# A change to a kernel

A Trainium2 kernel in raw Bass. Each change is traced through the code before it is run; then its result is given, and at the end why.

## The inputs

From the reference program:

~~~python
kernel_name = 'mk_flamingo_gated_d2_seqx_r4_0b75fa'
~~~

The reference program's inputs, by name, type and shape:

~~~text
x: float32 [2, 1024, 256]
ctx_1024: float32 [2, 77, 256]
mask_BxSxS2_bk1: bool [2, 1024, 77]
mask_BxS2_bk1: bool [2, 77]
g_xattn: float32 [2]
g_ffn: float32 [2]
L0_xattn_wq: float32 [16, 256, 64]
L0_xattn_bq: float32 [16, 64]
L0_xattn_wk: float32 [16, 256, 64]
L0_xattn_bk: float32 [16, 64]
L0_xattn_wv: float32 [16, 256, 64]
L0_xattn_bv: float32 [16, 64]
L0_xattn_wo: float32 [1024, 256]
L0_xattn_bo: float32 [256]
L0_ffn_cn_w1: float32 [256, 256]
L0_ffn_cn_b1: float32 [256]
L0_ffn_cn_w2: float32 [256, 128]
L0_ffn_cn_b2: float32 [128]
L0_ffn_cn_w3: float32 [128, 64]
L0_ffn_cn_b3: float32 [64]
L0_ffn_cn_w4: float32 [64, 1]
L0_ffn_cn_b4: float32 [1]
L0_ffn_gc_w1: float32 [256, 128]
L0_ffn_gc_b1: float32 [128]
L0_ffn_gc_w2: float32 [128, 64]
L0_ffn_gc_b2: float32 [64]
L0_ffn_gc_w3: float32 [64, 1]
L0_ffn_gc_b3: float32 [1]
L0_ffn_adaptive_range: float32 [1]
L1_xattn_Wq: float32 [256, 256]
L1_xattn_Wk: float32 [256, 256]
L1_xattn_Wv: float32 [256, 256]
L1_xattn_Wo: float32 [256, 256]
L1_ffn_w_router: float32 [256, 8]
L1_ffn_w1: float32 [8, 256, 512]
L1_ffn_w3: float32 [8, 256, 512]
L1_ffn_w2: float32 [8, 512, 256]
L1_ffn_ws1: float32 [256, 512]
L1_ffn_ws3: float32 [256, 512]
L1_ffn_ws2: float32 [512, 256]
~~~

## The kernel

This version passes the check below. Parts that the changes do not touch are left out, as marked.

~~~python
from contextlib import ExitStack
import concourse.bass as bass
from concourse import mybir
P = 128
B, S, D = 2, 1024, 256
T = B * S // P
TB = T // B
KD = D // P
NK = 77
H = 16
DK = 64
HD = D // H
# ... lines 13 to 30 left out
NE = 8
F = 512
FC = F // P
# ... lines 34 to 37 left out
DOUBLES = (2 * B * S - NE * (2 * P - 1) + 2 * P - 1) // (2 * P)
ONE = 2 * DOUBLES
LEFT = SLOTS - ONE
WHOLE = (2 * B * S - NE * (P - 1) + P - 1) // P - ONE
ROUNDS = DOUBLES - 1
MIXED = LEFT - WHOLE
MIXED0 = MIXED - ROUNDS
EARLY = 4
LEAD = WHOLE + MIXED0
# ... lines 47 to 74 left out
    last = min(c * P + P, HK) - 1
    return c * P // NK, last // NK - c * P // NK + 1
class Chain:
# ... lines 78 to 88 left out
    def enter(self, turn, each):
        self.at = self.n + (self.base if isinstance(self.base, int) else 0)
# ... lines 91 to 94 left out
def after(eng, sem, value):
    if not isinstance(value, int) or value > 0:
# ... lines 97 to 101 left out
def build(nc, x, ctxT, maskT, mask1, consts, small, wk0, wv0, wq0T, wo0, bo0, cw1, cw2, cw3, cw4,
          gw1, gw2, gw3, wq1, wk1, wv1, wo1, wr, w1, w3, w2, ws1, ws3, ws2, out, dbg=None):
    st = ExitStack()
    with st:
        def sb(name, cols, dt=F32, rows=P):
            return st.enter_context(nc.sbuf_tensor(name, [rows] + (cols if isinstance(cols, list) else [cols]), dt))
        def sem(name):
            return st.enter_context(nc.semaphore(name))
        ps = st.enter_context(nc.psum_tensor("ps", [P, 8, 512], F32))
# ... lines 111 to 202 left out
        wb = cut(late, 0, [2, KD, F])
        up_of_part = [None, cut(late, 2048, [2, KD, F]), cut(late, 4096, [2, KD, F]),
# ... lines 205 to 211 left out
        yo = [cut(masks, 1600 + 256 * p, [D]) for p in range(4)]
# ... lines 213 to 233 left out
        to = [masks[:, 2624 + k:2625 + k].bitcast(U32) for k in range(4)]
        to2 = [masks[:, 2632 + k:2633 + k].bitcast(U32) for k in range(4)]
# ... lines 236 to 244 left out
        s_h s_sil s_hs s_y s_res r_exp h_ld h_ua h_uv h_w2 d_ld d_lw d_tx d_xt d_h d_sil d_hh d_y d_yc d_to d_meta e_ld0 e_ld1 e_tx e_xt e_h e_sil e_hh e_th e_hTa e_hTv e_y e_yc e_pick e_meta e_to e_to2 e_add st_out""".split()
# ... lines 246 to 248 left out
        def slot_of(s):
            if is_mixed(s):
                return ONE + WHOLE + ROUNDS + s - EARLY
            return ONE + (s if s < EARLY else s - MIXED0)
        def adds(n):
            return 16 * (n + sum(is_mixed(s) for s in range(n)))
# ... lines 255 to 260 left out
        def _(sp):
            sp.dma_start(ctx[:], ctxT).then_inc(q["ld_ctx"], 16)
            def weights(dst, src, n, name):
# ... lines 264 to 271 left out
            weights(wk_s, wk0, 0, "ld_k0")
            weights(wk_s, wk0, 1, "ld_k1")
            weights(wv_s, wv0, 0, "ld_v0")
            sp.dma_start(wq_s[:, 0:4, :], wq_rows[:, 0:4, :]).then_inc(q["ld_q"], 16)
            tiles(0, 2, "ld_x0")
            weights(wv_s, wv0, 1, "ld_v1")
# ... lines 278 to 321 left out
                sp.wait_ge(q["s_res"], 2 * o + 2)
                t = GROUPS[o]
                sp.dma_start(out[t * P:(t + 4) * P, :].rearrange("(t p) d -> p t d", p=P),
                             xs[:, t:t + 4, :]).then_inc(q["st_out"], 16)
            for o in range(NG - 2):
                store(o)
            sp.wait_ge(q["r_scat0"], T * 16)
            sp.wait_ge(q["r_scat1"], T * 16)
            def load(s):
                after(sp, q["e_tx"], s - 1)
                after(sp, q["e_meta"], s - 1)
                sp.dma_start(xg[s % 2], rows_in[slot_of(s) * P:slot_of(s) * P + P, :]).then_inc(q[f"e_ld{s % 2}"], 16)
            def up_weights(e, to_w, signal):
                for w, src in enumerate((w1, w3)):
                    sp.dma_start(to_w[:, w, :, :], src[bass.ds(e, 1), :, :].rearrange("a (k p) n -> p (a k) n", p=P)
                                 ).then_inc(q[signal], 16)
            def part_weights(slot, sig, free):
                sp.wait_ge(q[sig], free)
                e = sp.value_load(sei[PART:PART + 1, bass.ds(slot, 1)], min_val=0, max_val=NE - 1)
                up_weights(e, up_of_part[1], "h_ld")
            def round_rows(j):
                sp.wait_ge(q["e_tx"], LEAD + j)
                sp.wait_ge(q["e_meta"], LEAD + j)
                sp.dma_start(xg[0], rows_in[bass.ds((ONE + WHOLE + j) * P, P), :]).then_inc(q["e_ld0"], 16)
            def pair_rows(j):
                for u in range(2):
                    sp.dma_start(xg2[u], rows_in[bass.ds((2 * j + u) * P, P), :]).then_inc(q["d_ld"], 16)
            def pair_weights(j):
# ... lines 350 to 358 stand in the diff
                pair_rows(j)
            load(0)
            load(1)
            load(2)
            load(3)
            store(NG - 2)
            store(NG - 1)
            load(4)
            sp.wait_ge(q["r_exp"], 1)
            part_weights(slot_of(EARLY), "s_y", 2 * NG)
            load(5)
            pair_rows(0)
            pair_weights(0)
            load(6)
            load(7)
            part_weights(ONE + WHOLE, "e_h", 2 * (EARLY + 1))
            sp.wait_ge(q["e_tx"], LEAD - 1)
            sp.wait_ge(q["e_meta"], LEAD - 1)
            sp.dma_start(xg[0], rows_in[(ONE + WHOLE) * P:(ONE + WHOLE + 1) * P, :]).then_inc(q["e_ld0"], 16)
            for j in range(1, ROUNDS):
                next_pair(j)
# ... lines 380 to 387 stand in the diff
            pool.dma_start(par[:], small).then_inc(q["ld_par"], 16)
            pool.dma_start(con[:], consts).then_inc(q["ld_con"], 16)
            pool.dma_start(mask_u8[:], maskT).then_inc(q["ld_mask"], 16)
            pool.dma_start(mrow_u8[:], mask1).then_inc(q["ld_mask"], 16)
            nc.gpsimd.memset(va.rearrange("p b c h e -> p (b c h e)"), 0.0).then_inc(q["va_fill"], 1)
            nc.gpsimd.memset(mhalf[:], -0.5).then_inc(q["pool_seq"], 1)
            pool.wait_ge(q["ld_con"], 16)
            nc.gpsimd.tensor_copy(id_bf, ident[0:NK, 0:NK]).then_inc(q["mask_done"], 1)
            pool.wait_ge(q["ld_mask"], 32)
            nc.gpsimd.tensor_scalar(mlhs[:], mask_u8[:], BIG, -BIG, ALU.mult, ALU.add).then_inc(q["mask_done"], 1)
            pool.wait_ge(q["su_shift"], 2)
            for j in (6, 7):
                nc.gpsimd.tensor_tensor(wq_s[:, j, :], wq_s[:, j, :], shift[:, j:j + 1].to_broadcast([P, D]),
                                        ALU.add).then_inc(q["su_w2"], 1)
            pool.wait_ge(q["pool_seq"], 1)
            def reciprocal_roots(n):
                a, z = NORMS[n]
                pool.wait_ge(q["var_done"], n + 1)
                nc.gpsimd.tensor_tensor(quarters(rstd[:])[:, :, a:z, :], quarters(vare[:])[:, :, a:z, :],
                                        quarters(mhalf[:])[:, :, a:z, :], ALU.pow).then_inc(q["rstd_done"], 1)
            def update(n):
                g, c = ffn_group(n), tt[n % 2]
                pool.wait_ge(q["f_a4"], n + 1)
                pool.wait_ge(q["f_upd"], n + 4)
                x0, x1 = st_x[:, 0, g, :], st_x[:, 1, g, :]
                nc.gpsimd.tensor_tensor(u0, c, x1, ALU.mult).then_inc(q["f_prod"], 1)
                nc.gpsimd.tensor_tensor(u1, c, x0, ALU.mult).then_inc(q["f_prod"], 1)
                pool.wait_ge(q["f_prod"], 2 * (n - 9))
                nc.gpsimd.tensor_tensor(x0, x0, u0, ALU.add).then_inc(q["f_sum"], 1)
                pool.wait_ge(q["f_sum"], n - 9)
                nc.gpsimd.tensor_tensor(x1, x1, u1, ALU.subtract).then_inc(q["f_upd"], 1)
            for n in range(7):
                reciprocal_roots(n)
            update(10)
            update(11)
            for n in range(7, len(NORMS)):
                reciprocal_roots(n)
            pool.wait_ge(q["r_zero"], 16 * SLOTS)
            pool.wait_ge(q["r_row"], 1)
            for k in range(2):
                pool.wait_ge(q["r_pos"], k + 1)
                for t in range(T):
                    after(pool, q[f"r_scat{t % 2}"], 16 * (T // 2 * k + t // 2))
                    pool.indirect_dma_start(rows_in[:, :], bass.IndirectOffsetOnAxis(ap=idx[k][:, t:t + 1], axis=0),
                                            trow[:, t, :], None).then_inc(q[f"r_scat{t % 2}"], 16)
            def accumulate(index, rows):
                pool.indirect_dma_start(out[:, :], bass.IndirectOffsetOnAxis(ap=index, axis=0),
                                        rows, None, compute_op=ALU.add).then_inc(q["e_add"], 16)
            pool.wait_ge(q["st_out"], 16 * (NG + 1))
            pool.drain()
            def by_choice(buf, done):
                accumulate(to[buf][:, 0:1], yo[buf])
                pool.wait_ge(q["e_add"], done + 16)
                accumulate(to2[buf][:, 0:1], yo[buf])
            for n in range(LEAD):
                pool.wait_ge(q["e_yc"], n + 1)
                after(pool, q["e_add"], adds(n))
                if is_mixed(n):
# ... lines 446 to 468 stand in the diff
                return nc.tensor.matmul(o, l, r, start=start, stop=stop, **kw)
            def tr(o, i, rows=P):
                return nc.tensor.transpose(o, i, ident[0:rows, 0:rows])
            pe.wait_ge(q["warm_done"], 1)
            for n in range(4):
                mm(ps[:, 7, 0:2 * P], warm[:, 0:P], warm)
            def project(w, n):
                for j in range(4 * n, 4 * n + 4):
                    u = j // 3
                    o = ps[:, 3 * w + u, PW * (j - 3 * u):PW * (j - 3 * u) + PW]
                    for k in range(KD):
                        last = mm(o, (wk_s, wv_s)[w][:, k, P * j:P * j + P], ctx[:, k, :], k == 0, k == KD - 1)
                    if j % 3 == 2 or j == PAIRS - 1:
                        last.then_inc(q["su_mm"], 1)
            pe.wait_ge(q["ld_ctx"], 16)
            pe.wait_ge(q["ld_k0"], 16)
            project(0, 0)
            pe.wait_ge(q["ld_k1"], 16)
            project(0, 1)
            pe.wait_ge(q["ld_v0"], 16)
            project(1, 0)
            pe.wait_ge(q["mask_done"], 2)
            pe.wait_ge(q["su_kv"], 1)
            for t in range(T):
                last = mm(ps[:, (6, 7, 0)[t // 6], NK * (t % 6):NK * (t % 6) + NK],
                          mlhs[:, t // TB, P * (t % TB):P * (t % TB) + P], id_bf)
                if t % 6 == 5 or t == T - 1:
                    last.then_inc(q["n_seed_mm"], 1)
# ... lines 497 to 505 left out
            def unit(n):
# ... lines 507 to 511 left out
                for j in range(j0, j1):
                    for r in range(2):
                        rows = slice(64 * r, 64 * r + 64)
                        last = mm(ps[:, UNIT_BANKS[n][r], PW * (j - j0):PW * (j - j0) + PW],
# ... lines 516 to 537 left out
            def turn_out(g):
# ... lines 539 to 542 left out
                elif g - 4 in TURNS_ACT:
# ... lines 544 to 551 left out
            def su1(w):
                pe.wait_ge(q["ld_l1"], 160)
                pe.wait_ge(q["f_a4"], 2 * w + 3)
                if w == 0:
                    for m in range(2):
                        for k in range(KD):
                            last = mm(ps[:, 7, PW * m:PW * m + PW], wk1s[:, k, P * m:P * m + P], ctx[:, k, :],
                                      k == 0, k == KD - 1)
                else:
                    for b in range(B):
                        for k in range(KD):
                            last = mm(ps[0:NK, 7, D * b:D * b + D], ctx[:, k, NK * b:NK * b + NK], wv1s[:, k, :],
# ... lines 564 to 577 left out
            def scores0(i, k, seeded=True):
# ... lines 579 to 581 left out
                for u, (a, z) in enumerate(UNITS):
# ... lines 583 to 585 left out
                    else:
                        mm(ps[:, u, 0:n], mlhs[:, p, 0:P], spread(id_bf, 1, [NK, z - a, NK]), True, True)
                    for m in range(KD):
                        last = mm(ps[:, u, 0:n], xnT[p][:, m, :], gk[:, p, m, NK * a:NK * z], False, m == KD - 1,
                                  skip_group_check=True)
                    last.then_inc(q["n_sc"], 1)
            def pv0(i, k, groups=(0, 1, 2)):
# ... lines 593 to 596 left out
                for j in groups:
                    pe.wait_ge(q["n_pt"], 3 * t + j + 1)
                    for c in range(*PTG[j]):
                        last = mm(ps[:, 6 + p, 0:D], pt[p][:, c, :], vo[:, p, c, :], c == 0, c == KC - 1)
# ... lines 601 to 641 left out
            def net1(n, o):
                g = ffn_group(n)
                pe.wait_ge(q["f_upd"], n + 1)
                for m in range(KD):
                    last = mm(ps[:, 4 * (n % 2) + o, :], fw1[:, m, P * o:P * o + P], st_x[:, m, g, :],
                              m == 0, m == KD - 1)
                last.then_inc(q["f_l1"], 1)
            def net2(n):
                pe.wait_ge(q["f_a1"], 2 * n + 2)
                for m in range(KD):
                    last = mm(ps[:, 4 * (n % 2) + 2, :], fw2[:, m, :], h1[n % 2][:, m, :], m == 0, m == KD - 1)
                last.then_inc(q["f_l2"], 1)
            def net3(p):
                pe.wait_ge(q["f_a2"], 2 * p + 2)
                after(pe, q["f_a4"], 2 * p)
                mm(ps[0:64, 3, :], fw3[:], h2[0])
                mm(ps[64:P, 3, :], fw3[:], h2[1]).then_inc(q["f_l3"], 1)
            def net4(p):
# ... lines 660 to 662 left out
                for k in range(2):
                    rows = slice(64 * k, 64 * k + 64)
                    mm(ps[:, 7 - 4 * k, :], fw4[rows], h3[p % 2][rows, :]).then_inc(q["f_l4"], 1)
# ... lines 666 to 694 left out
            def pooled(l, r, o, n):
                pe.wait_ge(q["f_gact"] if n else q["f_gcx"], n if n else 1)
                for m in range(len(l)):
                    last = mm(o, l[m], r[m], m == 0, m == len(l) - 1)
# ... lines 699 to 727 left out
            def keep_warm(n, bank):
                for _ in range(n):
                    mm(ps[:, bank, :], fw1[:, 0, 0:P], fw1[:].rearrange("p k n -> p (k n)"))
# ... lines 731 to 745 left out
            def queries(i, k, x=True, a=True):
                n = 2 * i + k
                pe.wait_ge(q["a_xt"], n + 1)
                if x:
                    for o in range(2):
                        for m in range(KD):
                            last = mm(ps[:, 7, P * o:P * o + P], wq1s[:, m, P * o:P * o + P], xa[:, m, :],
                                      m == 0, m == KD - 1)
                if a:
                    for m in range(KD):
                        last = mm(ps[:, 7, D:2 * D], xa[:, KD + m, :], wo1s[:, m, :], m == 0, m == KD - 1)
                last.then_inc(q["a_qm"], 1)
            def scores1(i, k, seeded=True):
# ... lines 759 to 761 left out
                for m in range(2):
                    for r in range(4):
# ... lines 764 to 766 left out
                        last = mm(ps[:, r, PW * m:PW * m + PW], qT[p][rows, m, :], kb1[rows, p, m, :],
# ... lines 768 to 770 left out
            def pv1(i, k):
# ... lines 772 to 774 left out
                for c in range(KC):
# ... lines 776 to 778 left out
                    last = mm(ps[:, 6, 17 * h0:17 * (h0 + n)], pt[p][:, c, :], va[:, p, c, 0:n, :],
# ... lines 780 to 794 left out
            for b in range(B):
                last = mm(ps[:, 4, NK * b:NK * b + NK], ones_bf[0:1, :], mrow[b])
# ... lines 797 to 800 left out
            for r in range(4):
                last = mm(ps[:, r, 0:4 * NK], ones_bf[0:1, :], spread(mrow[0], 1, [1, 4, NK]))
# ... lines 803 to 844 left out
            def logits():
                pe.wait_ge(q["r_ev"], 2 * NG)
                for m in range(KD):
                    for o in range(NG):
                        last = mm(ps[32 * o:32 * o + 32, 6, :], wrs[:, m, :], xT[o][:, m, :], m == 0, m == KD - 1)
# ... lines 850 to 867 left out
            def s_up(o, f, parts_of=range(2)):
                n = 4 * o + f
                after(pe, q["s_hs"], n - 2)
                for w in parts_of:
                    for m in range(KD):
                        last = mm(ps[:, 2 * (n % 3) + w, :], sw13[:, w, m, P * f:P * f + P],
                                  xT[o][:, m, :], m == 0, m == KD - 1)
                    last.then_inc(q["s_h"], 1)
            def s_down(o, u, js=range(2)):
                pe.wait_ge(q["s_hs"], 4 * o + 4)
                after(pe, q["s_res"], 2 * o + u - 1)
                for j in js:
                    for f in range(FC):
                        at = P * (2 * u + j)
                        last = mm(ps[:, 6 + u, D * j:D * j + D], hs[o % 2][:, f, at:at + P], sw2[:, f, :],
# ... lines 883 to 903 left out
            mm(ps[:, 7, 0:T * NE], up_bf[:], rhs, True, True, skip_group_check=True)
            for t in range(1, T + 1):
                last = mm(ps[:, 7, t * NE:(T + 1) * NE], ones_bf[:], rhs[:, 0:(T + 1 - t) * NE], False, True,
# ... lines 907 to 939 left out
            def up_parts(e, w, m):
                return [up_of(e, w, m)] + [u[:, w, m, :] for u in up_of_part[1:]]
            def down_parts(e, f):
                return [down_of(e, f)] + [d[:, f, :] for d in down_of_part[1:]]
            def parts_there(k):
                pe.wait_ge(q["h_ld"], 32 * k + 32)
                pe.wait_ge(q["h_ua"], 2 * k + 2)
                pe.wait_ge(q["h_uv"], 2 * k + 2)
            def quarters_mm(o, left, weights, start, stop):
                for h, w in enumerate(weights):
                    rows = slice(PART * h, PART * h + PART)
                    last = mm(o[rows, :], left[:, rows], w, start, stop)
                return last
            def e_up(i, k, slots=()):
# ... lines 954 to 960 left out
                for w in range(2):
                    o = ps[:, 2 * p + w, :]
                    for m in range(KD):
                        if is_mixed(s):
                            last = quarters_mm(o, xgT[p][:, m, :], up_parts(e, w, m), m == 0, m == KD - 1)
                        else:
                            last = mm(o, xgT[p][:, m, :], up_of(e, w, m), m == 0, m == KD - 1)
                    last.then_inc(q["e_h"], 1)
                    if w == 0:
                        experts = [expert_of(n) for n in slots]
                return experts
# ... lines 972 to 978 left out
                        last = tr(ps[:, 5 + u, P * f:P * f + P], hh[k % 2][:, P * (2 * u + f):P * (2 * u + f) + P])
                    last.then_inc(q["e_th"], 1)
            def e_down(s, e):
                pe.wait_ge(q["e_hTa"], s + 1)
                pe.wait_ge(q["e_hTv"], s + 1)
                if is_mixed(s):
                    pe.wait_ge(q["h_w2"], (PARTS - 1) * (s - EARLY + 1))
                after(pe, q["e_yc"], s)
                for f in range(FC):
                    if is_mixed(s):
                        last = quarters_mm(ps[:, 7, 0:D], hT[s % 2][:, f, :], down_parts(e, f), f == 0, f == FC - 1)
                    else:
                        last = mm(ps[:, 7, 0:D], hT[s % 2][:, f, :], down_of(e, f), f == 0, f == FC - 1)
                last.then_inc(q["e_y"], 1)
            def e_step(n, slots=()):
                e, *rest = e_up(n // 2, n % 2, (slot_of(n - 2),) + slots)
                e_hidden_t(n // 2, n % 2 - 1)
                e_trans(n // 2, n % 2 + 1)
                if n == LEAD - 1:
                    pair_trans(0)
                e_down(n - 2, e)
                return rest
            def pair_trans(j):
                pe.wait_ge(q["d_ld"], 32 * j + 32)
                after(pe, q["d_hh"], 4 * j)
                after(pe, q["d_xt"], j)
                for u in range(2):
                    for m in range(KD):
# ... lines 1007 to 1015 stand in the diff
                    elif f < 2:
                        pe.wait_ge(q["e_hh"], LEAD + j + 1)
                    elif isinstance(j, int) and j == 0:
                        pe.wait_ge(q["e_hh"], LEAD)
                    else:
# ... lines 1021 to 1033 stand in the diff
                    for n, f in enumerate(PAIR_ORDER):
                        if u == 0:
                            pe.wait_ge(q["d_hh"], 4 * j + max(n + 1, 2))
                        last = mm(ps[:, 2 + u, 0:D], hT2[:, f, P * u:P * u + P],
                                  down_of(e, f), n == 0, n == FC - 1)
                    last.then_inc(q["d_y"], 1)
            def mixed_trans(j):
                pe.wait_ge(q["e_ld0"], 16 * (LEAD // 2) + 16 + 16 * j)
                pe.wait_ge(q["e_xt"], LEAD + j)
                for m in range(KD):
                    last = tr(ps[:, 4, P * m:P * m + P], xg[0][:, P * m:P * m + P])
                last.then_inc(q["e_tx"], 1)
            def mixed_up(j, e):
                pe.wait_ge(q["e_xt"], LEAD + j + 1)
                parts_there(MIXED0 + j)
                pe.wait_ge(q["d_xt"], j + 1)
                for w in range(2):
                    if isinstance(j, int) and j == 0:
                        pe.wait_ge(q["e_hh"], LEAD - 1)
                    else:
                        pe.wait_ge(q["d_hh"], 4 * j + w - 1)
                    for m in range(KD):
                        last = quarters_mm(ps[:, w, :], xgT[0][:, m, :], up_parts(e, w, m), m == 0, m == KD - 1)
                    last.then_inc(q["e_h"], 1)
            def mixed_hidden_t(j):
                pe.wait_ge(q["e_hh"], LEAD + j + 1)
                pe.wait_ge(q["e_hTa"], LEAD + j)
                pe.wait_ge(q["e_hTv"], LEAD + j)
                for u in range(2):
                    for f in range(2):
                        last = tr(ps[:, 5 + u, P * f:P * f + P], hh[0][:, P * (2 * u + f):P * (2 * u + f) + P])
                    last.then_inc(q["e_th"], 1)
            def mixed_down(j, e):
                pe.wait_ge(q["e_hTa"], LEAD + j + 1)
                pe.wait_ge(q["e_hTv"], LEAD + j + 1)
                pe.wait_ge(q["h_w2"], (PARTS - 1) * (MIXED0 + 1) + (PARTS - 1) * j)
                pe.wait_ge(q["e_yc"], LEAD + j)
                for f in range(FC):
                    last = quarters_mm(ps[:, 7, 0:D], hT[0][:, f, :], down_parts(e, f), f == 0, f == FC - 1)
                last.then_inc(q["e_y"], 1)
            def round_rest(j, e2, e1, e_next):
                mixed_hidden_t(j)
                pair_down(j, e2, (0,))
                mixed_trans(j + 1)
                pair_trans(j + 1)
                pair_down(j, e2, (1,))
                mixed_down(j, e1)
                mixed_up(j + 1, e_next)
            def round_(j):
                round_rest(j, *pair_up(j, (2 * j, ONE + WHOLE + j, ONE + WHOLE + j + 1)))
            pe.wait_ge(q["s_hs"], 4 * NG - 1)
            s_down(NG - 1, 0)
            e_trans(0, 0)
            s_down(NG - 1, 1, (0,))
            e_trans(0, 1)
            s_down(NG - 1, 1, (1,))
            pe.wait_ge(q["ld_w13"], 32 * NE)
            pe.wait_ge(q["ld_w2"], 16 * NE)
            e_up(0, 0)
            e_trans(0, 2)
            e_up(0, 1)
            e_hidden_t(0, 0)
            for n in range(2, LEAD - 1):
                e_step(n)
            e1, e8 = e_step(LEAD - 1, (ONE + WHOLE, slot_of(LEAD - 2)))
            mixed_up(0, e1)
            e_down(LEAD - 2, e8)
            e_hidden_t(0, LEAD - 1)
            e2, e1, e_next, e9 = pair_up(0, (0, ONE + WHOLE, ONE + WHOLE + 1, slot_of(LEAD - 1)))
            e_down(LEAD - 1, e9)
# ... lines 1104 to 1116 stand in the diff
            def copy(o, i):
                return nc.scalar.activation(o, i, ACT.Copy)
            act.wait_ge(q["ld_par"], 16)
            nc.scalar.activation(gate[:], par[:, V_GX:V_GX + 4], ACT.Tanh).then_inc(q["gate_done"], 1)
            def shifted(j0, j1):
                for j in range(j0, j1):
                    nc.scalar.activation(wq_s[:, j, :], wq_s[:, j, :], ACT.Identity,
                                         bias=shift[:, j:j + 1]).then_inc(q["su_w"], 1)
            act.wait_ge(q["ld_q"], 16)
            for j in range(4):
                last = nc.scalar.activation(cut(middle, D * j, [D]), wq_s[:, j, :], ACT.Copy, accum_out=wsum[:, j:j + 1])
            last.then_inc(q["su_wsum"], 1)
            act.wait_ge(q["su_shift"], 1)
            shifted(0, 4)
            for n in range(3):
                act.wait_ge(q["n_seed_mm"], n + 1)
                t0, t1 = 6 * n, min(6 * n + 6, T)
                copy(seed0[:, t0:t1, :].rearrange("p t k -> p (t k)"),
                     ps[:, (6, 7, 0)[n], 0:NK * (t1 - t0)]).then_inc(q["n_seeds"], 1)
            act.wait_ge(q["su_shift"], 2)
            shifted(4, 6)
            def even_rows(n):
                act.wait_ge(q["su_pa"], n + 1)
                copy(heads_rows(n, 0), unit_bank(n, 0)).then_inc(q["su_ea"], 1)
            def turned_out(g):
                b, c0 = TURNS[g][0], 2 * TURNS[g][1]
                act.wait_ge(q["su_turn"], g + 1)
                if c0 + 2 < KC:
                    ins = nc.scalar.activation(vo[:, b, c0:c0 + 2, :], turned(g), ACT.Copy, scale=gate[:, 0:1])
# ... lines 1146 to 1387 left out
            def e_xt(i, k):
                s = 2 * i + k
                act.wait_ge(q["e_tx"], s + 1)
                after(act, q["e_h"], 2 * (s - 1))
# ... lines 1392 to 1397 left out
            def e_silu(i, k):
                s = 2 * i + k
                act.wait_ge(q["e_h"], 2 * s + 1)
# ... lines 1401 to 1404 left out
            def down_copy(h, slot):
                e = part_expert(h, slot)
                copy(down_of_part[h].rearrange("p f d -> p (f d)"),
                     w2s[:, bass.ds(e, 1), :, :].rearrange("p a f d -> p (a f d)")).then_inc(q["h_w2"], 1)
            def up_copy(e, w):
                copy(up_of_part[2][:, w, :, :].rearrange("p k n -> p (k n)"),
# ... lines 1411 to 1421 left out
            def pair_silu(j, turns=range(FC)):
                for n in turns:
                    f = PAIR_ORDER[n]
                    act.wait_ge(q["d_h"], 4 * j + n + 1)
                    if not isinstance(j, int) or j > 0:
                        act.wait_ge(q["d_hh"], 4 * j - 3 + n)
                    nc.scalar.activation(sil2[f], ps[:, f, 0:2 * P], ACT.Silu).then_inc(q["d_sil"], 1)
            def mixed_silu(j):
                act.wait_ge(q["e_h"], 2 * LEAD + 1 + 2 * j)
                act.wait_ge(q["e_hh"], LEAD + j)
                nc.scalar.activation(sil[0], ps[:, 0, :], ACT.Silu).then_inc(q["e_sil"], 1)
            def mixed_ht(j):
                act.wait_ge(q["e_th"], 2 * LEAD + 1 + 2 * j)
                act.wait_ge(q["e_y"], LEAD + j)
                copy(hT[0][:, 0:2, :].rearrange("p f t -> p (f t)"), ps[:, 5, 0:2 * P]).then_inc(q["e_hTa"], 1)
            def mixed_xt(j):
                act.wait_ge(q["e_tx"], LEAD + 1 + j)
                act.wait_ge(q["e_h"], 2 * LEAD + 2 * j)
                copy(xgT[0].rearrange("p k t -> p (k t)"), ps[:, 4, 0:D]).then_inc(q["e_xt"], 1)
            def round_rest(j, downs_free):
                slot = ONE + WHOLE + j
                pair_silu(j, (0,))
                act.wait_ge(q["e_h"], 2 * LEAD + 2 * j + 2)
                e = part_expert(2, slot + 1)
                up_copy(e, 0)
                pair_silu(j, (1,))
                up_copy(e, 1)
                pair_silu(j, (2,))
                act.wait_ge(q["e_y"], downs_free)
                down_copy(1, slot)
                pair_silu(j, (3,))
                down_copy(2, slot)
                mixed_ht(j)
                down_copy(3, slot)
                mixed_xt(j + 1)
                pair_xt(j + 1)
            def round_(j):
                mixed_silu(j)
                round_rest(j, LEAD + j)
            e_xt(0, 0)
            e_xt(0, 1)
            e_silu(0, 0)
            e_xt(0, 2)
            e_silu(0, 1)
            e_ht(0, 0)
            act.wait_ge(q["r_exp"], 1)
            for n in range(2, LEAD):
                e_step(n)
                if n == EARLY - 2:
                    act.wait_ge(q["s_h"], 2 * FC * NG)
                    e = part_expert(2, slot_of(EARLY))
                    for w in range(2):
                        up_copy(e, w)
                if EARLY - 1 <= n < EARLY + 2:
                    down_copy(n - EARLY + 2, slot_of(EARLY))
                if n == EARLY + 2:
                    act.wait_ge(q["e_h"], 2 * (EARLY + 1))
                    e = part_expert(2, ONE + WHOLE)
                    for w in range(2):
                        up_copy(e, w)
            mixed_silu(0)
            e_ht(0, LEAD - 1)
# ... lines 1484 to 1498 stand in the diff
        def _(dve):
            v = nc.vector
            seq = Chain(dve, q["dve_seq"])
            def norm_stats(tile):
                seq.mark(v.bn_stats(stats[:, tile, :], xs[:, tile, :]))
            def norm(o, tile):
                return v.tensor_scalar(o, xs[:, tile, :], mv[:, tile, 0:1], rstd[:, tile:tile + 1]
                                       if isinstance(tile, int) else rstd[:, bass.ds(tile, 1)],
                                       ALU.subtract, ALU.mult)
            def variances(n):
                a, z = NORMS[n]
                seq.sync()
                for b in range(B):
                    for t in range(TB * b + 2 * a, TB * b + 2 * z):
                        seq.mark(v.bn_aggr(mv[:, t, :], stats[:, t, :]))
                seq.sync()
                v.tensor_scalar(quarters(vare[:])[:, :, a:z, :], quarters(mv[:, :, 1])[:, :, a:z, :], EPS, None,
                                ALU.add).then_inc(q["var_done"], 1)
            v.memset(warm, 0.0).then_inc(q["warm_done"], 1)
            v.memset(vo[64:P, :, KC - 1, :], 0.0).then_inc(q["vo_fill"], 1)
            v.memset(wrs[:], 0.0).then_inc(q["vo_fill"], 1)
            seq.mark(v.memset(spare, 0.0))
            seq.mark(v.memset(ones_bf[:], 1.0))
            seq.mark(v.memset(den[:], 0.0))
            for p in range(2):
                seq.mark(v.memset(pt[p][:, KC - 1, :], 0.0))
            seq.sync()
            for p in range(2):
# ... lines 1527 to 1845 left out
            def slots():
# ... lines 1847 to 1932 left out
            slots()
# ... lines 1934 to 1953 left out
            def meta_of(slot, turn_n, rows, ready, each=1, mixed=False):
                meta = slot_meta[:, bass.ds(slot, 1), :].rearrange("p a n -> p (a n)")
                token, nowhere = rows[:, D:D + 1], con[:, C_SP:C_SP + 1]
                if mixed:
# ... lines 1958 to 1960 left out
                    v.scalar_tensor_tensor(meta[:, 0:1], rows[:, D + 3:D + 4], sexp[:, bass.ds(slot, 1)], far_row,
                                           ALU.is_equal, ALU.mult)
                v.scalar_tensor_tensor(meta[:, 1:2], rows[:, D + 3:D + 4], sexp[:, bass.ds(slot, 1)],
                                       rows[:, D + 2:D + 3], ALU.is_equal, ALU.mult).then_inc(q["e_pick"], 1)
                if mixed:
                    dve.wait_ge(q["e_pick"], turn_n + 1)
                    v.tensor_tensor(meta[:, 2:3], token, meta[:, 0:1], ALU.subtract)
                    v.tensor_tensor(meta[:, 0:1], meta[:, 0:1], nowhere, ALU.add)
                else:
                    v.tensor_copy(meta[:, 0:1], token)
                dve.wait_ge(q["e_pick"], turn_n + 1)
                v.tensor_tensor(meta[:, 1:2], meta[:, 1:2], rows[:, D + 1:D + 2], ALU.add).then_inc(q[ready], each)
            def e_meta(i, k):
                s = 2 * i + k
                dve.wait_ge(q[f"e_ld{k}"], 16 * (i + 1))
                meta_of(slot_of(s), s + sum(is_mixed(n) for n in range(s)), xg[k], "e_meta", mixed=is_mixed(s))
            def metas(j, mixed=True):
# ... lines 1978 to 1980 left out
                if mixed:
                    dve.wait_ge(q["e_ld0"], 16 * (LEAD // 2) + 16 + 16 * j)
                    meta_of(ONE + WHOLE + j, LEAD + MIXED0 + 2 + 4 * j, xg[0], "e_meta", mixed=True)
# ... lines 1984 to 1989 left out
            def e_hh(i, k):
                s = 2 * i + k
                dve.wait_ge(q["e_h"], 2 * s + 2)
# ... lines 1993 to 1995 left out
            def to_rows(slot, buf, mixed):
                meta = slot_meta[:, bass.ds(slot, 1), :].rearrange("p a n -> p (a n)")
                if mixed:
                    v.tensor_copy(to2[buf], meta[:, 2:3]).then_inc(q["e_to2"], 1)
                v.tensor_copy(to[buf], meta[:, 0:1]).then_inc(q["e_to"], 1)
                return meta
            def e_y(s):
                after(dve, q["e_add"], adds(max(0, s - 3)))
                meta = to_rows(slot_of(s), s % 4, is_mixed(s))
                dve.wait_ge(q["e_y"], s + 1)
                dve.wait_ge(q["e_to"], s + 1)
                if is_mixed(s):
                    dve.wait_ge(q["e_to2"], s + 1 - EARLY)
                v.tensor_scalar(yo[s % 4], ps[:, 7, 0:D], meta[:, 1:2], None, ALU.mult).then_inc(q["e_yc"], 1)
            def e_step(n):
                e_ht(n // 2, n % 2 - 1)
                e_hh(n // 2, n % 2)
                if n + 2 < LEAD:
                    e_meta(n // 2 + 1, n % 2)
                e_y(n - 2)
            def pair_hh(j, turns=range(FC)):
                for n in turns:
                    f = PAIR_ORDER[n]
                    dve.wait_ge(q["d_h"], 4 * j + n + 1)
                    dve.wait_ge(q["d_sil"], 4 * j + n + 1)
                    after(dve, q["d_y"], 2 * j)
                    v.tensor_tensor(hT2[:, f, :], sil2[f], ps[:, f, 2 * P:4 * P], ALU.mult).then_inc(q["d_hh"], 1)
            def pair_yo(j, us=range(2)):
# ... lines 2024 to 2037 stand in the diff
                dve.wait_ge(q["e_th"], 2 * LEAD + 2 * j)
                v.tensor_tensor(hh[0], sil[0], ps[:, 1, :], ALU.mult).then_inc(q["e_hh"], 1)
            def mixed_ht(j):
                dve.wait_ge(q["e_th"], 2 * LEAD + 2 + 2 * j)
                dve.wait_ge(q["e_y"], LEAD + j)
                v.tensor_copy(hT[0][:, 2:4, :].rearrange("p f t -> p (f t)"), ps[:, 6, 0:2 * P]).then_inc(q["e_hTv"], 1)
            def mixed_y(j, buf):
                dve.wait_ge(q["e_add"], 64 * j + (adds(LEAD) - 64))
                meta = to_rows(ONE + WHOLE + j, buf, True)
                dve.wait_ge(q["e_y"], LEAD + j + 1)
                dve.wait_ge(q["e_to"], LEAD + j + 1)
                dve.wait_ge(q["e_to2"], MIXED0 + 1 + j)
                v.tensor_scalar(yo[buf], ps[:, 7, 0:D], meta[:, 1:2], None, ALU.mult).then_inc(q["e_yc"], 1)
            def part_expert(slot):
                return dve.value_load(sei[PART * 3:PART * 3 + 1, bass.ds(slot, 1)], min_val=0, max_val=NE - 1)
            def up_copy(e, w):
                v.tensor_copy(up_of_part[3][:, w, :, :].rearrange("p k n -> p (k n)"),
                              w13[:, bass.ds(e, 1), w, :, :].rearrange("p a k n -> p (a k n)")).then_inc(q["h_uv"], 1)
            def pair_hidden(j):
                pair_hh(j, (0,))
                dve.wait_ge(q["e_h"], 2 * LEAD + 2 * j + 2)
                e = part_expert(ONE + WHOLE + j + 1)
                up_copy(e, 0)
                pair_hh(j, (1,))
                up_copy(e, 1)
                pair_hh(j, (2, 3))
            def round_(j, buf):
                mixed_y(j - 1, 1 - buf)
                mixed_hh(j)
                pair_hidden(j)
                mixed_ht(j)
# ... lines 2069 to 2073 left out
            e_meta(1, 0)
            e_ht(0, 0)
            e_hh(0, 1)
            e_meta(1, 1)
            for n in range(2, LEAD):
                e_step(n)
                if n == EARLY - 2:
                    dve.wait_ge(q["st_out"], 16 * (NG + 1))
                    e = part_expert(slot_of(EARLY))
                    for w in range(2):
                        up_copy(e, w)
                if n == EARLY + 2:
                    dve.wait_ge(q["e_h"], 2 * (EARLY + 1))
                    e = part_expert(ONE + WHOLE)
                    for w in range(2):
                        up_copy(e, w)
            metas(0)
            mixed_hh(0)
            e_y(LEAD - 2)
            e_ht(0, LEAD - 1)
            pair_hidden(0)
            e_y(LEAD - 1)
            mixed_ht(0)
            metas(1)
            pair_yo(0)
            dve.wait_ge(q["e_add"], adds(LEAD - 1))
            with dve.Fori(0, (ROUNDS - 2) // 2) as i:
                round_(2 * i + 1, 1)
                round_(2 * i + 2, 0)
# ... lines 2103 to 2112 stand in the diff
            pair_yo(ROUNDS)
def kernel(**inputs):
    import numpy as np
    import concourse.bacc as bacc
    from concourse.bass_utils import run_bass_kernel_spmd as run
    a = {k: np.asarray(v) for k, v in inputs.items()}
    con = np.zeros((P, C_N), np.float32)
    row = np.arange(P)
    con[:, C_ID:C_ID + P] = np.eye(P)
    con[:, C_UP:C_UP + P] = row[:, None] < row[None, :]
    con[:, C_BD:C_BD + 8] = row[:, None] // HD == np.arange(8)[None, :]
    for c in range(KC):
        h0, n = heads_of(c)
        for j in range(n):
            con[:, C_IN + 3 * c + j] = (c * P + row) // NK == h0 + j
    con[:, C_RE:C_RE + NE] = NE - np.arange(NE)
    con[:, C_TH:C_TH + T] = P * np.arange(T)
    con[:, C_SL:C_SL + SLOTS] = np.arange(SLOTS)
    con[:, C_SG] = np.where(row < 64, 1.0, -1.0)
    con[:, C_TK:C_TK + T + 1] = row[:, None] + P * np.arange(T + 1)
    small = np.zeros((P, V_N), np.float32)
    small[:, V_GX:V_GX + 2] = a["g_xattn"]
    small[:, V_GF:V_GF + 2] = a["g_ffn"]
    small[:, V_AR] = a["L0_ffn_adaptive_range"]
    small[:, V_GB3] = a["L0_ffn_gc_b3"]
    small[:, V_CB4] = a["L0_ffn_cn_b4"]
    small[:, V_CB1:V_CB1 + 2] = a["L0_ffn_cn_b1"].reshape(2, P).T
    small[:, V_CB2] = a["L0_ffn_cn_b2"]
    small[:64, V_CB3] = a["L0_ffn_cn_b3"]
# ... lines 2142 to 2169 left out
    out = nc.dram_tensor("out_rows", (B * S + P, D), F32, kind="ExternalOutput").ap()
# ... lines 2171 to 2173 left out
~~~

## The check

Each version is built for the chip and then run in the instruction-level simulator with its race detector on. The run must end, and the outputs must be finite and agree with the reference within bounds. A version can fail by a data race, a semaphore race, a deadlock, NaN or inf, wrong values, a read of memory that it has not written, or a refusal by the build. The simulator fills memory that was never written with NaN and refuses most reads of bytes that still belong to an earlier tile.

## Change 1, to the kernel above

~~~diff
--- before.py
+++ after.py
@@ -350,9 +350,14 @@
                 e = sp.value_load(sei[0:1, bass.ds(2 * j, 1)], min_val=0, max_val=NE - 1)
                 if isinstance(j, int) and j == 0:
                     sp.wait_ge(q["s_h"], 2 * FC * NG)
+                elif isinstance(j, int) and j == ROUNDS:
+                    sp.wait_ge(q["e_h"], 2 * LEAD + 2 * ROUNDS)
                 else:
                     sp.wait_ge(q["d_h"], 4 * j)
-                up_weights(e, wb, "d_lw")
+                if isinstance(j, int) and j == ROUNDS:
+                    up_weights(e, up_of_part[1], "h_ld")
+                else:
+                    up_weights(e, wb, "d_lw")
             def next_pair(j):
                 sp.wait_ge(q["d_tx"], j)
                 sp.wait_ge(q["d_meta"], 4 * j)
@@ -380,8 +385,8 @@
                 round_rows(j)
                 part_weights(ONE + WHOLE + j, "e_h", 2 * LEAD + 2 * j)
                 pair_weights(j)
+            pair_weights(ROUNDS)
             next_pair(ROUNDS)
-            pair_weights(ROUNDS)
             sp.wait_ge(q["e_add"], adds(LEAD) + 64 * ROUNDS + 32)
         @block.gpsimd
         def _(pool):
@@ -446,23 +451,27 @@
                     by_choice(n % 4, adds(n))
                 else:
                     accumulate(to[n % 4][:, 0:1], yo[n % 4])
-            def pair(j, done):
-                pool.drain()
+            def pair(j, done, bufs=(2, 3)):
                 pool.wait_ge(q["e_add"], done)
                 for u in range(2):
                     pool.wait_ge(q["d_yc"], 2 * j + u + 1)
                     pool.wait_ge(q["d_to"], 2 * j + u + 1)
-                    accumulate(to[2 + u][:, 0:1], yo[2 + u])
+                    accumulate(to[bufs[u]][:, 0:1], yo[bufs[u]])
             def mixed(j, done):
                 pool.wait_ge(q["e_yc"], LEAD + j + 1)
                 pool.wait_ge(q["e_add"], done)
                 by_choice(j % 2, done)
             for j in range(ROUNDS - 1):
+                pool.drain()
                 pair(j, adds(LEAD) + 64 * j)
                 mixed(j, adds(LEAD) + 64 * j + 32)
-            mixed(ROUNDS - 1, adds(LEAD) + 64 * (ROUNDS - 1))
+            last = (ROUNDS - 1) % 2
+            pool.wait_ge(q["e_yc"], LEAD + ROUNDS)
+            accumulate(to2[last][:, 0:1], yo[last])
+            pool.wait_ge(q["e_add"], adds(LEAD) + 64 * (ROUNDS - 1) + 16)
+            accumulate(to[last][:, 0:1], yo[last])
             pair(ROUNDS - 1, adds(LEAD) + 64 * (ROUNDS - 1) + 32)
-            pair(ROUNDS, adds(LEAD) + 64 * ROUNDS)
+            pair(ROUNDS, adds(LEAD) + 64 * ROUNDS, (ROUNDS % 2, (ROUNDS - 1) % 2))
         @block.tensor
         def _(pe):
             def mm(o, l, r, start=True, stop=True, **kw):
@@ -1007,9 +1016,12 @@
                         at = D * u + P * m
                         last = tr(ps[:, 1, at:at + P], xg2[u][:, P * m:P * m + P])
                 last.then_inc(q["d_tx"], 1)
-            def pair_up(j, slots, between=None):
+            def pair_up(j, slots, between=None, weights=wb):
                 pe.wait_ge(q["d_xt"], j + 1)
-                pe.wait_ge(q["d_lw"], 32 * j + 32)
+                if isinstance(j, int) and j == ROUNDS:
+                    pe.wait_ge(q["h_ld"], 32 * MIXED + 32)
+                else:
+                    pe.wait_ge(q["d_lw"], 32 * j + 32)
                 for n, f in enumerate(PAIR_ORDER):
                     if f < 2 and isinstance(j, int) and j == ROUNDS:
                         pe.wait_ge(q["d_hh"], 4 * j)
@@ -1021,13 +1033,13 @@
                         pe.wait_ge(q["d_yc"], 2 * j + f - 3)
                     for w in range(2):
                         for m in range(KD):
-                            last = mm(ps[:, f, 2 * P * w:2 * P * w + 2 * P], wb[:, w, m, P * f:P * f + P],
+                            last = mm(ps[:, f, 2 * P * w:2 * P * w + 2 * P], weights[:, w, m, P * f:P * f + P],
                                       xgT2[0][:, :, m, :], m == 0, m == KD - 1)
                     last.then_inc(q["d_h"], 1)
                     if n == 0:
                         experts = [expert_of(slot) for slot in slots]
-                    if n == 1 and between is not None:
-                        between()
+                    if between is not None:
+                        between(n, experts)
                 return experts
             def pair_down(j, e, us=range(2)):
                 for u in us:
@@ -1104,13 +1116,16 @@
             round_rest(0, e2, e1, e_next)
             with pe.Fori(1, ROUNDS - 1) as j:
                 round_(j)
-            e2, e1, e_last = pair_up(ROUNDS - 1, (2 * ROUNDS - 2, ONE + WHOLE + ROUNDS - 1, 2 * ROUNDS),
-                                     lambda: mixed_hidden_t(ROUNDS - 1))
-            mixed_down(ROUNDS - 1, e1)
+            def last_mixed(n, experts):
+                if n == 0:
+                    mixed_hidden_t(ROUNDS - 1)
+                if n == 2:
+                    mixed_down(ROUNDS - 1, experts[1])
+            e2, e1, e_last = pair_up(ROUNDS - 1, (2 * ROUNDS - 2, ONE + WHOLE + ROUNDS - 1, 2 * ROUNDS), last_mixed)
             pair_down(ROUNDS - 1, e2, (0,))
             pair_trans(ROUNDS)
             pair_down(ROUNDS - 1, e2, (1,))
-            pair_up(ROUNDS, ())
+            pair_up(ROUNDS, (), weights=up_of_part[1])
             pair_down(ROUNDS, e_last)
         @block.scalar
         def _(act):
@@ -1484,15 +1499,14 @@
             round_rest(0, EARLY + 1)
             with act.Fori(1, ROUNDS - 1) as j:
                 round_(j)
-            mixed_silu(ROUNDS - 1)
             act.wait_ge(q["e_y"], LEAD + ROUNDS - 1)
             down_copy(1, ONE + WHOLE + ROUNDS - 1)
+            mixed_silu(ROUNDS - 1)
+            down_copy(2, ONE + WHOLE + ROUNDS - 1)
             pair_silu(ROUNDS - 1, (0,))
-            down_copy(2, ONE + WHOLE + ROUNDS - 1)
-            pair_silu(ROUNDS - 1, (1,))
+            mixed_ht(ROUNDS - 1)
             down_copy(3, ONE + WHOLE + ROUNDS - 1)
-            mixed_ht(ROUNDS - 1)
-            pair_silu(ROUNDS - 1, (2, 3))
+            pair_silu(ROUNDS - 1, (1, 2, 3))
             pair_xt(ROUNDS)
             pair_silu(ROUNDS)
         @block.vector
@@ -2024,14 +2038,18 @@
                 for u in us:
                     if u == 0 and isinstance(j, int) and j == 0:
                         dve.wait_ge(q["e_add"], adds(LEAD))
-                    elif u == 0 and isinstance(j, int) and j == ROUNDS:
-                        dve.wait_ge(q["e_add"], 64 * j + adds(LEAD))
+                    elif isinstance(j, int) and j == ROUNDS:
+                        dve.wait_ge(q["e_add"], 64 * (j - 1) + adds(LEAD) + 32 * u)
                     elif u == 0:
                         dve.wait_ge(q["e_add"], 64 * j + (adds(LEAD) - 32))
                     meta = slot_meta[:, bass.ds(2 * j + u, 1), :].rearrange("p a n -> p (a n)")
+                    buf = (j + u) % 2 if isinstance(j, int) and j == ROUNDS else 2 + u
+                    if isinstance(j, int) and j == ROUNDS:
+                        v.tensor_copy(to[buf], meta[:, 0:1]).then_inc(q["d_to"], 1)
                     dve.wait_ge(q["d_y"], 2 * j + u + 1)
-                    v.tensor_scalar(yo[2 + u], ps[:, 2 + u, 0:D], meta[:, 1:2], None, ALU.mult).then_inc(q["d_yc"], 1)
-                    v.tensor_copy(to[2 + u], meta[:, 0:1]).then_inc(q["d_to"], 1)
+                    v.tensor_scalar(yo[buf], ps[:, 2 + u, 0:D], meta[:, 1:2], None, ALU.mult).then_inc(q["d_yc"], 1)
+                    if not isinstance(j, int) or j < ROUNDS:
+                        v.tensor_copy(to[buf], meta[:, 0:1]).then_inc(q["d_to"], 1)
             def mixed_hh(j):
                 dve.wait_ge(q["e_h"], 2 * LEAD + 2 + 2 * j)
                 dve.wait_ge(q["e_sil"], LEAD + j + 1)
@@ -2103,10 +2121,11 @@
             last = ROUNDS - 1
             mixed_y(last - 1, (last - 1) % 2)
             mixed_hh(last)
-            pair_hh(last, (0, 1))
+            pair_hh(last, (0,))
             mixed_ht(last)
-            pair_hh(last, (2, 3))
+            pair_hh(last, (1, 2))
             mixed_y(last, last % 2)
+            pair_hh(last, (3,))
             metas(ROUNDS, False)
             pair_yo(last)
             pair_hh(ROUNDS)
~~~

### Trace

1. Hunks in order.
 - SP `pair_weights`: for j == ROUNDS it waits on `e_h` and loads `up_of_part[1]`, signalling `h_ld` instead of `wb`/`d_lw`. `pair_weights(ROUNDS)` moves ahead of `next_pair(ROUNDS)`.
 - Pool: `drain` moves into the loop. `pair` gains `bufs`. The last mixed slot adds `to2` before `to`, with a different wait. The last pair uses buffers 0 and 1.
 - PE `pair_up`: `weights` argument, `h_ld` wait, callback after every n. `mixed_down(ROUNDS-1)` moves inside `pair_up`.
 - ACT: tail reordered (`mixed_silu`, `down_copy`, `mixed_ht`).
 - DVE `pair_yo(ROUNDS)`: buffers `to`/`yo` 0 and 1, earlier `e_add` thresholds, `to` written first. Tail of `pair_hh`/`mixed_y` reordered.

2. Constants. DOUBLES = (4096 - 2040 + 255)//256 = 9, so ONE = 18 and ROUNDS = 8. WHOLE = 3207//128 - 18 = 7. SP issues load(0) to load(7), then the round row at `xg[0]`, which gives LEAD = 8 and MIXED0 = 1. Then MIXED = 9 and `adds(8)` = 16*9 = 144. Final SP wait: 144 + 512 + 32 = 688. Adds issued: 144 for the lead, 9 pairs * 32 = 288, 8 mixed * 32 = 256, total 688. It agrees.

3. Weights of pair 8. Can the load overwrite parts still being read? `up_of_part[1]` is read by `mixed_up`, whose last call is j = 7. `e_h` is 16 after the lead and 32 after `mixed_up(7)`. SP waits `2 * LEAD + 2 * ROUNDS` = 32, so all reads are done. The earlier `h_ld` loads number 2 + 7 = 9 slots, 288; PE passed 288 in `parts_there(8)` before those reads. The new pair of DMAs takes it to 320, and PE waits `32 * MIXED + 32` = 320. Both cuts are `[2, KD, F]`, so the indexing `weights[:, w, m, ...]` fits. Closed.

4. Does moving the weights first block SP? `e_h` = 32 comes from `mixed_up(7)` inside `round_rest(6)`, which needs rows and weights issued for j = 7, all earlier on SP. `pair_rows(8)` afterwards still waits `d_tx` 8 and `d_meta` 32, which need none of the moved load. No cycle.

5. PE/ACT/DVE tail for round 7. PE n=0 raises `d_h` to 29 and runs `mixed_hidden_t(7)`, which waits `e_hh` 16. DVE `mixed_hh(7)` needs `e_sil` 16; ACT gives it after `e_y` 15 (from `mixed_down(6)`) and `down_copy(1)`. After n=2, PE runs `mixed_down(7)`: it waits `e_hTa` and `e_hTv` 16, `h_w2` 6 + 21 = 27 and `e_yc` 15. ACT reaches `mixed_ht(7)` after `pair_silu(7,(0,))`, then `down_copy(3)`; neither needs n=3. DVE reaches `mixed_ht(7)` after `pair_hh(last, (0,))`, needing `d_h` and `d_sil` 29 and `d_y` 14. `e_yc` 15 is from `mixed_y(6)`, earlier. Then `pair_hh(1, 2)` needs `d_h` 31, posted before the callback, and `mixed_y(7)` needs `e_y` 16 from that callback. `pair_hh(3)` follows and needs n=3, which PE reaches. No deadlock.

6. PSUM in that tail. Bank 7 is written by `mixed_down(7)` only after `e_yc` 15 (bank read by `mixed_y(6)`). Banks 5 and 6 are guarded by `e_hTa`/`e_hTv` 15. `experts` is assigned at n == 0 before `between(n, experts)`, so `experts[1]` exists at n == 2. Closed.

7. New early read of `meta` by `v.tensor_copy(to[buf], meta[:, 0:1])` in `pair_yo(8)`. It was written in `metas(ROUNDS, False)`. Is there a wait between? `pair_hh(8)` waits `d_h`, and `pair_up(8)` for f of 2 and 3 waits `d_yc` 15 and 16, raised by `pair_yo(7)`, which DVE executes after `metas`. A wait chain from later DVE work stands between. Closed.

8. Pool `e_add`, by hand. Loop j = 6: `pair(6, 528)` runs to 560. `mixed(6, 560)` adds `to[0]` up to 576, waits 576, then issues `to2[0]`, which will bring 592. The removed `mixed(7, 592)` waited for 592 before the next add. The new code only has `pool.wait_ge(q["e_yc"], LEAD + ROUNDS)`, that is 16, then `accumulate(to2[last]...)` with last = 1. Does `e_yc` 16 imply `e_add` 592? `mixed_y(7)` waits `64*7 + (144 - 64)` = 528. `pair_yo(6)`'s threshold is 496 and `pair_yo(7)`'s 560 comes later. None reaches 592. So `to2[0]` and `to2[1]` can be in flight together, each adding 16 to `e_add`, from 576 to 608.

9. Do they clash in `out`? A token's non-first choice occurs once, so useful rows look disjoint. Rows sent "nowhere" use `con[:, C_SP]`, whose column definition and `far_row` lie in left-out lines; overlap of spare rows is plausible but not proved. The Trainium skill's DMA page warns that an accumulate beside another on the same bytes loses an addition. Loss in spare rows would not damage the answer, though it could be reported as a data race.

10. Waits that can see those two DMAs. Pool's next wait is 144 + 448 + 16 = 608, the whole sum, so it is sound. DVE `pair_yo(8)`, u = 0, waits `64 * (j - 1) + adds(LEAD) + 32 * u` = 448 + 144 = 592. That is an intermediate value while two DMAs share the semaphore: 576 plus some engine completions of `to2[0]` plus some of `to2[1]` can make it. The Trainium skill's DMA page states this directly: two DMAs in flight on one semaphore let a wait pass before the earlier has fully landed, and the same queue does not order completions.

11. Does something else force the order? The waits in `pair_hh(8)` and on `d_y` 17 carry no `e_add` 592. The preceding DVE `e_add` wait is 560. So nothing does. The protected buffer is real: u = 0 gives buf = 8 % 2 = 0, and DVE writes `yo[0]`, still the source of `to2[0]` if that DMA is incomplete. The old threshold, 656, was a complete sum.

12. Do the passing waits have the same shape? `pair` issues two adds together, but thresholds such as 528 and 560 are sums after which the next add is issued only on reaching them. The `r_scat0`/`r_scat1` split also keeps one semaphore per in-flight transfer. So 592 is a new kind of wait.

13. u = 1 waits 624: `to[1]` is issued only after 608, and pair(7) only after 624. Sound, and `yo[1]` is then free. Pool's pair(8) waits 656 and `d_to`/`d_yc` 17 and 18. The dropped drains leave these semaphore waits in place.

14. Weighing: the weights, PE, ACT and DVE order all close. The defect is the missing 592 wait on Pool combined with DVE's wait at 592, which two unordered DMAs can satisfy. A semaphore race is the likeliest report. A data race on the spare rows of `out` comes second, since it rests on unseen lines. A pass remains possible if same-queue increments are taken as ordered.

Verdict before the run: it fails with a semaphore race (chance of passing: 36 in 100).

### Result

The version failed with a data race.

~~~text
RaceCondition: Single-core race (core 0)
READ(out_rows) without proper synchronization with prior op WRITE(out_rows) that updates e_add to 592, but this READ only waited on e_add >= 576. Both are SDMA packets (numbered per (queue, engine) ring, over the whole run, in the order their producers registered them): prior is packet #72 on SWDGE queue 0 (qPoolDynamic) engine 0; current is packet #73 on SWDGE queue 0 (qPoolDynamic) engine 0: same ring (engine 0), but no packet from #72 up to (not including) #73 carries DMB, and a bit on the later packet itself orders nothing before it. Remedy: DMB on the earlier packet (or one between them)  [cut]
Prior Instruction I-933 :  PL DMACopy out=[dt.float32@out_rows_set:[[256, 2176], [1, 256]]] in=[dt.float32@masks_set+1600:[[4000, 128], [1, 256]], dt.uint32@masks_set+2632:[[4000, 128], [1, 1]], R[Pool_last_index_931]] queue=qPoolDynamic mode=Copy oob_is_err=True cce_op=AluOpType.add single_packet=False ant_dge_precooked=False  update:S[e_add]+=16
Current Instruction I-937 :  PL DMACopy out=[dt.float32@out_rows_set:[[256, 2176], [1, 256]]] in=[dt.float32@masks_set+1856:[[4000, 128], [1, 256]], dt.uint32@masks_set+2633:[[4000, 128], [1, 1]], R[Pool_last_index_935]] queue=qPoolDynamic mode=Copy oob_is_err=True cce_op=AluOpType.add single_packet=False ant_dge_precooked=False  update:S[e_add]+=16
~~~

## Trying a fix

Step 8 found it: I-933 is the `to2[0]` accumulate that brings `e_add` to 592, and I-937 is `to2[1]`, issued after a wait for only 576. The removed `mixed` call waited for 592, so that wait must return; it also closes step 10.

~~~diff
--- before.py
+++ after.py
@@ -468,4 +468,5 @@
             last = (ROUNDS - 1) % 2
             pool.wait_ge(q["e_yc"], LEAD + ROUNDS)
+            pool.wait_ge(q["e_add"], adds(LEAD) + 64 * (ROUNDS - 1))
             accumulate(to2[last][:, 0:1], yo[last])
             pool.wait_ge(q["e_add"], adds(LEAD) + 64 * (ROUNDS - 1) + 16)
~~~

The wait is 144 + 448 = 592, every add issued before it, so `to2[1]` starts only once `to2[0]` has landed. The thresholds 592 and 624 in `pair_yo(ROUNDS)` then count complete sums. No cycle arises, since 592 needs only earlier adds. The remaining risk is a second fault hidden by the first, in the reordered tail, the dropped drains or buffers laid out in left-out lines. Chance of passing: 84 in 100.

The patched version passed the check.

The run confirms that the 592 wait cures the fault. It restores a wait the kernel had before and gives up only the overlap of `to2[0]` with `to2[1]`; adding `to2` before `to` and the rest of the change stay. Step 10's hazard never had a report of its own, so its closing rests on counting, and the dropped drains were not tested alone. The patched version was not run on a chip.

## Why change 1 failed

An accumulate reads its destination and writes it later, so one that may touch rows of an earlier one must be ordered after that one's completion, which here a wait for its full count would show. The Trainium skill's DMA page gives the rule: additions can be lost otherwise, and one queue does not order a later DMA's read after an earlier DMA's write. Before the change, `pool.wait_ge(q["e_add"], done)` in `mixed` supplied the count. The shared rows are likely the spare ones, whose definitions are left out. On a chip an addition to shared rows can be lost, but harm to the kept output is not shown.

The trace in hindsight. Steps 8 and 9 reached the cause, but step 14 ranked the wrong report first. Step 9 left the overlap of spare rows at "plausible but not proved", and step 14 set it below the shared-semaphore count.

The printed arithmetic shows more. `meta[:, 2:3]`, from which `to2` is copied, is `token` minus the matched part, while `to` is that part plus `nowhere`. The `to2` adds of both slots thus likely send their matching entries to spare rows, and these adds also read their destination.

Order was missed as well. Pool issues `to2[1]` on `e_yc` 16, while DVE's 592 wait sits in `pair_yo(ROUNDS)`, later in the program, so the memory conflict likely shows first.

Step 12 left unused that `pair` already issues two accumulates with no `e_add` wait between them and passes, which makes the destination rows the deciding point.

The second hazard, DVE's wait at 592, was not reported. In the patched version Pool waits 592 before the next add, so the increment that DVE does not count is ordered after those it counts.

To carry over. When a change drops the completion wait between an accumulating DMA and another access to its destination tensor, compare the bytes that the two touch, spare rows included. Where they may overlap, the later access must be ordered after the earlier DMA's completion, as by a wait for its full count.
